# A change to a kernel

A Trainium2 kernel in raw Bass. Each change is traced through the code before it is run; then its result is given, and at the end why.

## The inputs

The reference program's inputs, by name, type and shape:

~~~text
L0_attn_x: float32 [4, 512, 256]
L0_attn_Wq: float32 [256, 512]
L0_attn_Wk: float32 [256, 128]
L0_attn_Wv: float32 [256, 128]
L0_attn_Wo: float32 [512, 256]
L0_attn_lambda_q1: float32 [16]
L0_attn_lambda_k1: float32 [16]
L0_attn_lambda_q2: float32 [16]
L0_attn_lambda_k2: float32 [16]
L0_attn_gn_w: float32 [512]
L0_attn_gn_b: float32 [512]
L0_ffn_router_w: float32 [8, 256]
L0_ffn_w_gate_up: float32 [8, 256, 1024]
L0_ffn_w_down: float32 [8, 512, 256]
L0_ffn_shared_gate_up: float32 [256, 1024]
L0_ffn_shared_down: float32 [512, 256]
~~~

## The kernel

This version passes the check below. Parts that the changes do not touch are left out, as marked.

~~~python
from contextlib import ExitStack
import numpy as np
import concourse.bass as bass
from concourse import mybir
F32 = mybir.dt.float32
BF16 = mybir.dt.bfloat16
I32 = mybir.dt.int32
ALU = mybir.AluOpType
ACT = mybir.ActivationFunctionType
AX = mybir.AxisListType
P = 128
B, T, D = 4, 512, 256
H, KV, DH = 16, 4, 16
HS = 2 * H
DV = 2 * DH
QT = T // P
DC = D // P
# ... lines 18 to 22 left out
LAMBDA_INIT = 0.2
EPS = 1e-5
NEG = -1e30
BEGUN = 1
NP = 4
E, F = 8, 512
NTOK = B * QT
NROUTE = NTOK + E - 1
LOOPED = (NROUTE - 2) // 2
WUP = DC * 2 * F
# ... lines 33 to 46 stand in the diff
DIAG = [n for n, (qt, g, kt) in enumerate(STEPS) if kt == qt]
def banks(qt):
    per = max(1, QT // (qt + 1))
    return [list(range(i, i + per)) for i in range(0, HS, per)]
NBANK = [len(banks(qt)) for qt in range(QT)]
FIRST_ST = [min(n for n, s in enumerate(STEPS) if s[0] == qt) for qt in range(QT)]
# ... lines 53 to 59 left out
def bank_table(first):
    at = {}
    here = [(2, range(NBANK[2]), 0, 8), (3, range(NBANK[3]), 8, 20)] if first else \
           [(2, range(AHEAD, NBANK[2]), 0, 4), (3, range(NBANK[3]), 4, 19)]
    for back, rows in ((0, here), (-1, [(0, range(NBANK[0]), 24, 26), (1, range(NBANK[1]), 26, 30), (2, range(AHEAD), 30, 40)])):
        for qt, which, lo, hi in rows:
# ... lines 66 to 71 left out
TASKS = {n: [] for n in range(NSTEP)}
for _u in range(NUNIT - 1):
    _qt, _g = divmod(_u, KV)
    TASKS[FIRST_ST[_qt] + (_g + 1) * (_qt + 1) + 1].append(("norm", _u, 0))
TASKS[8].append(("mt", 2, 0))
# ... lines 77 to 86 stand in the diff
TASKS[27].append(("top", 0, 1))
TASKS[27].append(("gate", 0, 1))
# ... lines 89 to 102 stand in the diff
    return [t for t in TASKS[n] if t[2] == 0 or (t[2] < 0 and ahead) or (t[2] > 0 and post and (ahead or t[:2] not in SHARED))]
def body_tasks(ahead, post):
# ... lines 105 to 109 left out
    return sum(is_near(t[0]) for t in tasks)
FIRST, TURN = HEAD + body_tasks(True, False), BOUNDARY + body_tasks(True, True)
NEAR_HEAD, NEAR_TURN = near_count(FIRST), near_count(TURN)
# ... lines 113 to 121 stand in the diff
PREP = [("cos", 0), ("sin", 0), ("even", 0), ("odd", 0), ("cos", 1), ("sin", 1), ("rest", 0), ("even", 1), ("odd", 1),
        ("cos", 2), ("low", 0), ("sin", 2), ("rest", 1), ("even", 2), ("odd", 2), ("low", 1), ("rest", 2), ("low", 2)]
# ... lines 124 to 131 left out
def build(nc, x, wqk, wv, wo, lams, gnw, gnb, cos_d, sin_d, ident_d, mask_d,
# ... lines 133 to 141 left out
    with ctx:
        def sb(name, shape, dt=F32):
            return ctx.enter_context(nc.sbuf_tensor(name, shape, dt))
        def sem(name):
            return ctx.enter_context(nc.semaphore(name))
# ... lines 147 to 163 left out
        att = mine.take(QT * H * DV).rearrange("p (q h d) -> p q h d", q=QT, h=H)
        dev = mine.take(QT * H * DV).rearrange("p (q h d) -> p q h d", q=QT, h=H)
# ... lines 166 to 171 stand in the diff
        vo = mine.take(QT * KV * 2 * DV).rearrange("p (t g d) -> p t g d", t=QT, g=KV)
        xin = mine.take(QT * D).rearrange("p (n d) -> p n d", n=QT)
        xT = mine.take(DC * T).rearrange("p (c t) -> p c t", c=DC)
        ol = mine.take(2 * T).rearrange("p (u t) -> p u t", u=2)
        xres = mine.take(QT * D).rearrange("p (n d) -> p n d", n=QT)
        tables = sb("tables", [P, 3584])
        mine = Place(tables)
        cos = mine.take(T)
        sin = mine.take(T)
        wqk_sb = mine.take(DC * 3 * 2 * P).rearrange("p (c a h m) -> p c a h m", c=DC, a=3, h=2)
        wo_sb = mine.take(4 * D).rearrange("p (c n) -> p c n", c=4)
# ... lines 183 to 200 left out
        tail_zT = att.rearrange("p q h d -> p (q h d)").rearrange("p (q r t) -> p q r t", q=QT, r=4)
        late_hidT = tables[:, 0:QT * T].rearrange("p (c t) -> p c t", c=F // P)
        late_silus = ol
# ... lines 204 to 211 stand in the diff
        mask = sb("mask", [P, P], BF16)
        before = sb("before", [P, P], BF16)
# ... lines 214 to 219 left out
        mneg = sb("mneg", [P, QT, HS])
        msplit = sb("msplit", [P, 2, P], BF16)
# ... lines 222 to 232 stand in the diff
        rstd = sb("rstd", [P, 2])
        halfneg = sb("halfneg", [P, 1])
        zT = sb("zT", [P, 4, P])
        y = sb("y", [P, 2, D])
        zero_row = y[:, 0]
        x2T = sb("x2T", [P, DC, T])
        x2 = sb("x2", [P, NTOK, D])
# ... lines 240 to 246 stand in the diff
        chosenb = sb("chosenb", [P, NTOK, E], BF16)
        tiles_n = sb("tiles_n", [P, E])
# ... lines 249 to 260 left out
        s_ps = ctx.enter_context(nc.psum_tensor("s_ps", [P, 2, T], F32))
        wide_ps = ctx.enter_context(nc.psum_tensor("wide_ps", [P, 4, T], F32))
        st_ps, far = wide_ps[:, 0:RING], wide_ps[:, RING]
        up_ps = wide_ps[:].rearrange("p (u h) t -> p u h t", u=2)
        pv_ps = ctx.enter_context(nc.psum_tensor("pv_ps", [P, T], F32))
        misc = ctx.enter_context(nc.psum_tensor("misc", [P, T], F32))
        consts_loaded = sem("consts_loaded")
# ... lines 268 to 275 left out
        xres_loaded = sem("xres_loaded")
# ... lines 277 to 289 left out
        far_done = sem("far_done")
# ... lines 291 to 302 left out
        summed = sem("summed")
        centred = sem("centred")
        squared = sem("squared")
        stats_taken = sem("stats_taken")
# ... lines 307 to 320 stand in the diff
        shared_loaded = sem("shared_loaded")
        experts_loaded = sem("experts_loaded")
        gate_exp = sem("gate_exp")
        top_found = sem("top_found")
# ... lines 325 to 333 left out
        tail_taken = sem("tail_taken")
# ... lines 335 to 348 left out
        hidT_done = sem("hidT_done")
        silu_done = sem("silu_done")
        hid_done = sem("hid_done")
        down_full = sem("down_full")
        down_done = sem("down_done")
# ... lines 354 to 419 left out
        def _(sp):
            def load_x(b):
                sp.dma_start(xin[:], x[b].rearrange("(n p) d -> p n d", p=P)).then_inc(x_loaded, 16)
            sp.dma_start(ident[:], ident_d).then_inc(ident_loaded, 16)
            load_x(0)
            sp.dma_start(wqk_sb[:], wqk.rearrange("(c p) a h m -> p c a h m", p=P)).then_inc(wqk_loaded, 16)
            sp.dma_start(cos[:], cos_d).then_inc(consts_loaded, 16)
            sp.dma_start(sin[:], sin_d).then_inc(consts_loaded, 16)
            sp.dma_start(mask_f[:], mask_d).then_inc(consts_loaded, 16)
            sp.dma_start(wv_sb[:], wv.rearrange("(c p) m -> p c m", p=P)).then_inc(consts_loaded, 16)
# ... lines 430 to 437 stand in the diff
            sp.dma_start(w_sh[:, WUP:WEXP].rearrange("p (c n) -> p c n", c=F // P), s_down.rearrange("(c p) n -> p c n", p=P)).then_inc(shared_loaded, 16)
            sp.dma_start(tokens[:], tokens_d).then_inc(tokens_ready, 16)
            sp.dma_start(slot_tokens, spare_d).then_inc(tokens_ready, 16)
            sp.wait_ge(zero_ready, 1)
            sp.dma_start(sorted_rows.rearrange("(n p) d -> p n d", p=P), zero_row.unsqueeze(1).to_broadcast([P, NROUTE, D])).then_inc(zeroed, 16)
# ... lines 443 to 464 left out
            def max_rows(b, qt, fills):
                sp.wait_ge(near_done, fills)
                sp.dma_start(mrows[b, qt], mT[:, qt % 2, :]).then_inc(max_stored, 16)
                sp.wait_ge(max_stored, (b * QT + qt + 1) * 16)
# ... lines 469 to 475 stand in the diff
                    w = w_exp[:, e * WEXP:(e + 1) * WEXP]
                    sp.dma_start(w[:, 0:WUP].rearrange("p (c n) -> p c n", c=DC), w_up[e].rearrange("(c p) n -> p c n", p=P)).then_inc(experts_loaded, 16)
                    sp.dma_start(w[:, WUP:WEXP].rearrange("p (c n) -> p c n", c=F // P), w_down[e].rearrange("(c p) n -> p c n", p=P)).then_inc(experts_loaded, 16)
            def store_gated(b):
                sp.wait_ge(gated_done, b + 1)
# ... lines 481 to 487 stand in the diff
                    sp.wait_ge(st_full, prep_slot(b, 1))
# ... lines 489 to 503 left out
                else:
                    sp.wait_ge(st_full, st_at(b, LAST_ST[1], 1))
# ... lines 506 to 511 stand in the diff
            for high in (True, False):
# ... lines 513 to 521 left out
            body(0, True, False)
# ... lines 523 to 529 stand in the diff
            sp.wait_ge(centred, B)
            for b in range(B - 1):
                if b == B - 2:
                    sp.wait_ge(y_var, B * QT)
                sp.dma_start(gated[b], gated_rows[b].rearrange("(n p) d -> p n d", p=P)).then_inc(gated_loaded, 16)
            def load_tile(i, pair, r):
                if not (isinstance(pair, int) and pair == 0):
                    sp.wait_ge(turned, i - 1)
                sp.dma_start(xe[:, r], sorted_rows[bass.ds(i * P, P), :]).then_inc(tile_loaded[r], 16)
# ... lines 539 to 561 left out
        def _(pe):
# ... lines 563 to 601 left out
            def task(name, arg, b):
# ... lines 603 to 607 left out
                if name in ("late_gate", "late_up"):
# ... lines 609 to 611 left out
                    for ch in range(DC):
                        at = ch * 2 * F + half * F + arg * P
                        last = nc.tensor.matmul(s_ps[:, half], w_sh[:, at:at + P], x2T[:, ch, :], start=(ch == 0), stop=(ch == DC - 1))
                    last.then_inc(late_full, 1)
                if name == "late_down":
                    if arg == 0:
                        pe.wait_ge(late_silu, F // P)
                        pe.wait_ge(late_hid, F // P)
                    if arg >= 2:
                        pe.wait_ge(late_added, arg - 1)
                    for fc in range(F // P):
                        last = nc.tensor.matmul(s_ps[:, arg % 2, 0:D], late_hidT[:, fc, arg * P:(arg + 1) * P],
# ... lines 624 to 632 stand in the diff
                    last.then_inc(tail_turned, 1)
                if name not in MISC_TASKS:
                    return
                here = misc if is_near(name) else far
# ... lines 637 to 640 left out
                else:
# ... lines 642 to 647 stand in the diff
                            last = nc.tensor.matmul(here[:, t * P:(t + 1) * P], xT[:, c, t * P:(t + 1) * P], wv_sb[:, c, :],
                                                    start=(c == 0), stop=(c == DC - 1))
                elif name == "mt":
                    pe.wait_ge(split_done, b * QT + arg + 1)
                    last = nc.tensor.transpose(here[:, 0:P // 2].bitcast(BF16), msplit[:, arg % 2, :], identb[:])
                elif name == "norm":
                    pe.wait_ge(pv_done, b * NUNIT + arg + 1)
# ... lines 655 to 680 stand in the diff
                                                start=(ch == 0), stop=(ch == DC - 1))
                elif name in ("shared_gate", "shared_up"):
                    at = (F if name == "shared_up" else 0) + arg * P
                    for ch in range(DC):
                        last = nc.tensor.matmul(here[:], w_sh[:, ch * 2 * F + at:ch * 2 * F + at + P], x2T[:, ch, :],
                                                start=(ch == 0), stop=(ch == DC - 1))
                elif name == "shared_down":
                    for fc in range(F // P):
                        last = nc.tensor.matmul(here[:, 0:D], shared_hidT[:, fc, arg * P:(arg + 1) * P], w_sh[:, WUP + fc * D:WUP + (fc + 1) * D],
                                                start=(fc == 0), stop=(fc == F // P - 1))
                last.then_inc(near_full if is_near(name) else far_full, 1)
# ... lines 692 to 714 left out
            def body(b, prep_next, post):
# ... lines 716 to 720 left out
                for n in range(NSTEP):
# ... lines 722 to 724 left out
                    for part in (0, 1):
# ... lines 726 to 729 left out
                        for qt, i, back in (now[:(len(now) + 1) // 2], now[(len(now) + 1) // 2:])[part]:
                            if i == 0:
                                await_stacks(b - back, qt)
# ... lines 733 to 736 left out
            def boundary(b):
                for name, arg, back in BOUNDARY:
                    task(name, arg, b - back)
            pe.wait_ge(ident_loaded, 16)
# ... lines 741 to 746 stand in the diff
            for b in range(1, B - 1):
# ... lines 748 to 754 left out
            pe.wait_ge(far_done, other.n)
# ... lines 756 to 758 left out
            for fc in range(F // P):
                for half, done in ((0, tail_silu), (1, tail_hid)):
                    if fc > 0:
                        pe.wait_ge(done, fc)
                    for ch in range(DC):
                        at = ch * 2 * F + half * F + fc * P
                        last = nc.tensor.matmul(s_ps[:, half], w_sh[:, at:at + P], x2T[:, ch, :], start=(ch == 0), stop=(ch == DC - 1))
# ... lines 766 to 833 left out
        def _(act):
# ... lines 835 to 839 left out
            def cast(nb, part, pair):
# ... lines 841 to 844 left out
                else:
                    act.wait_ge(prep_done, (nb - 1) * NPREP + PREP_DONE[("rest", pair)])
                    nc.scalar.copy(parts[:, pair, :, 1], raw_q(pair)).then_inc(mid_done, 1)
# ... lines 848 to 855 left out
            def task(name, arg, b):
                if name == "square":
# ... lines 858 to 864 stand in the diff
                        act.wait_ge(late_hid, arg - 1)
                    nc.scalar.activation(late_silus[:, arg % 2], s_ps[:, 0], ACT.Silu).then_inc(late_silu, 1)
                if name == "tail_turn":
                    act.wait_ge(tail_turned, arg + 1)
                    nc.scalar.copy(tail_zT[:, arg], st_ps[:, arg % RING].rearrange("p (r t) -> p r t", r=4)).then_inc(tail_taken, 1)
                if name == "top":
                    act.wait_ge(top_found, b + 1)
                    nc.scalar.activation(gate[:, 0], top_now[:], ACT.Exp, scale=-1.0).then_inc(gate_exp, 1)
                if name not in MISC_TASKS:
                    return
                v = (near if is_near(name) else other).next()
                if name == "shared_gate":
# ... lines 877 to 883 stand in the diff
                elif name == "turn":
                    act.wait_ge(far_full, v)
                    nc.scalar.copy(zT[:], far.rearrange("p (r t) -> p r t", r=4)).then_inc(far_done, 1)
                elif name == "retake":
                    act.wait_ge(far_full, v)
                    nc.scalar.copy(x2T[:, :, arg * P:(arg + 1) * P], far[:, 0:D].rearrange("p (c t) -> p c t", c=DC)).then_inc(far_done, 1)
# ... lines 890 to 926 left out
            for part, before_it, done in ((0, "odd", start_high), (1, "rest", start_mid)):
                for pair in START_CASTS:
                    act.wait_ge(*started((before_it, pair)))
                    nc.scalar.copy(parts[:, pair, :, part], raw_q(pair)).then_inc(done, 1)
            for pair in START_CASTS:
                act.wait_ge(*started(("low", pair)))
                store_parts(act, 0, pair, 1, 3)
            for name, arg, _ in HEAD:
                task(name, arg, 0)
            def boundary(b):
                for name, arg, back in BOUNDARY:
                    task(name, arg, b - back)
# ... lines 939 to 976 left out
            for g in range(4):
                act.wait_ge(final_shifted, g + 1)
                for t in range(g * 4, g * 4 + 4):
                    ins = nc.scalar.activation(x2[:, t], x2[:, t], ACT.Identity, scale=rstdf[:, t:t + 1], bias=shift[:, t:t + 1])
                ins.then_inc(final_done, 1)
        @block.gpsimd
        def _(pool):
            c = Chain(pool, pool_chain)
            def prep(b, op):
# ... lines 986 to 993 left out
                elif what == "even":
                    pool.wait_ge(prep_done, base + PREP_DONE[("sin", pair)])
                elif what == "rest":
                    pool.wait_ge(high_done, (b - 1) * 3 + pair + 1)
                elif what == "low":
                    pool.wait_ge(mid_done, (b - 1) * 3 + pair + 1)
# ... lines 1000 to 1015 stand in the diff
            def body(b, prep_next, post):
                for n in range(NSTEP):
                    qt, g, kt = STEPS[n]
                    if kt == qt:
                        pool.wait_ge(st_done, st_at(b, n, 1))
                        pool.sem_inc(exps_taken, 1)
# ... lines 1022 to 1031 left out
                for name, arg, back in tasks_at(NSTEP - 1, prep_next, post):
                    task(name, arg, b - back)
# ... lines 1034 to 1051 stand in the diff
            pool.wait_ge(gated_done, B)
            for t in range(NTOK):
# ... lines 1054 to 1079 left out
        def _(dve):
# ... lines 1081 to 1083 left out
            def maximum(qt, i):
                v = bank.next()
                rows = banks(qt)[i]
                dve.wait_ge(bank_full, v)
                w = (qt + 1) * P
                nc.vector.tensor_reduce(out=mneg[:, qt, rows[0]:rows[-1] + 1],
                                        in_=s_ps[:, (v - 1) % 2, 0:len(rows) * w].rearrange("p (r k) -> p r k", r=len(rows)),
                                        axis=AX.X, op=ALU.max, negate=True).then_inc(bank_done, 1)
                if i == NBANK[qt] - 1:
                    dve.wait_ge(bank_done, v)
# ... lines 1094 to 1100 stand in the diff
                if name in MISC_TASKS:
                    v = (near if is_near(name) else other).next()
# ... lines 1103 to 1107 left out
                elif name == "norm":
# ... lines 1109 to 1112 left out
                    nc.vector.tensor_tensor(o12[:], t[:, :, :, 0:DV], rl[:].unsqueeze(3).to_broadcast([P, 4, 2, DV]), ALU.mult).then_inc(near_done, 1)
                    dve.wait_ge(near_done, v)
# ... lines 1115 to 1122 stand in the diff
                    for qt in range(QT):
                        ins = nc.vector.tensor_tensor(dev[:, qt], att[:, qt], mean, ALU.subtract)
                        if qt == QT - 2:
                            c.link(ins)
                        if qt == QT - 1:
                            ins.then_inc(far_done, 1)
# ... lines 1129 to 1146 stand in the diff
                    dve.sem_inc(stats_taken, 1)
                    c.link(nc.vector.bn_aggr(mv[:, arg % 2], st6[:]))
# ... lines 1149 to 1163 stand in the diff
                    nc.vector.tensor_tensor(late_hidT[:, arg], late_silus[:, arg % 2], s_ps[:, 1], ALU.mult).then_inc(late_hid, 1)
                elif name == "late_down":
# ... lines 1166 to 1194 stand in the diff
                    for qt, i, back in banks_at(b, n):
                        maximum(qt, i)
                    for name, arg, back in tasks_at(n, ahead, post):
                        task(name, arg, b - back, ahead)
# ... lines 1199 to 1205 stand in the diff
            c.link(nc.vector.memset(onesb[:], 1.0))
            c.link(nc.vector.memset(msplit[:, :, 2 * HS:P], 0.0))
# ... lines 1208 to 1210 left out
            dve.wait_ge(consts_loaded, NCONST * 16)
            nc.vector.tensor_copy(identb[:], ident[:]).then_inc(consts_ready, 1)
# ... lines 1213 to 1215 left out
            nc.vector.tensor_reduce(out=lams2[:], in_=lamp[:], axis=AX.X, op=ALU.add).then_inc(lam_summed, 1)
            dve.wait_ge(lam_exp, 1)
            c.link(nc.vector.tensor_tensor(neglam[:], lame[:, 1:2], lame[:, 0:1], ALU.subtract))
            nc.vector.tensor_scalar(neglam[:], neglam[:], -LAMBDA_INIT, None, ALU.add).then_inc(lam_ready, 1)
            start_prepare(dve, nc.vector, START_DVE, start_dve, att[:].rearrange("p q h d -> p (q h d)").rearrange("p (a h t) -> p a h t", a=2, h=2))
# ... lines 1221 to 1240 stand in the diff
            c.link(nc.vector.tensor_tensor(is_top[:], logits[:], top[:].unsqueeze(2).to_broadcast(tok), ALU.is_equal))
            c.link(nc.vector.tensor_scalar(is_top[:], is_top[:], -float(E), float(E), ALU.mult, ALU.add))
# ... lines 1243 to 1315 left out
            for g in range(4):
# ... lines 1317 to 1327 left out
                for t in range(g * 4, g * 4 + 4):
                    ins = nc.vector.bn_aggr(mvf[:, t], st6f[:, t])
# ... lines 1330 to 1334 left out
def kernel(**inputs):
# ... lines 1336 to 1343 left out
    cos = np.repeat(np.cos(angle.astype(np.float64)).T.astype(np.float32), 16, axis=0)
    sin = np.repeat(np.sin(angle.astype(np.float64)).T.astype(np.float32), 16, axis=0)
    i = np.arange(P)
# ... lines 1347 to 1353 stand in the diff
        "tokens_d": (np.arange(NTOK)[None, :] * P + i[:, None]).astype(np.int32),
        "spare_d": (NTOK * P + np.arange(NROUTE * P))[:, None].astype(np.int32),
# ... lines 1356 to 1365 left out
~~~

## The check

Each version is built for the chip and then run in the instruction-level simulator with its race detector on. The run must end, and the outputs must be finite and agree with the reference within bounds. A version can fail by a data race, a semaphore race, a deadlock, NaN or inf, wrong values, a read of memory that it has not written, or a refusal by the build. The simulator fills memory that was never written with NaN and refuses most reads of bytes that still belong to an earlier tile.

## Change 1, to the kernel above

~~~diff
--- before.py
+++ after.py
@@ -33,14 +33,11 @@
 WEXP = WUP + F // P * D
 class Chain:
     def __init__(self, eng, sem):
-        self.eng, self.sem, self.n, self.turns = eng, sem, 0, 0
+        self.eng, self.sem, self.n = eng, sem, 0
     def link(self, ins):
         self.n += 1
         ins.then_inc(self.sem, 1)
-        self.eng.wait_ge(self.sem, self.turns + self.n)
-    def turn(self, head, per, done):
-        assert self.n in (head, head + per), (self.n, head, per)
-        self.n, self.turns = head, done * per
+        self.eng.wait_ge(self.sem, self.n)
 STEPS = [(qt, g, kt) for qt in range(QT) for g in range(KV) for kt in range(qt + 1)]
 NSTEP = len(STEPS)
 NUNIT = QT * KV
@@ -77,10 +74,16 @@
 TASKS[20].append(("mt", 3, 0))
 TASKS[26].append(("mt", 0, -1))
 TASKS[30].append(("mt", 1, -1))
-PER_TILE = ("affine", "turn", "project", "x2", "retake", "logits")
+PER_TILE = ("turn", "project", "x2", "retake", "logits")
 SHARED = [(name, fc) for fc in range(F // P) for name in ("shared_gate", "shared_up")] + [("shared_down", t) for t in range(QT)]
-for _n, _name in ((0, "sum"), (1, "mean"), (2, "square"), (3, "sum_squares"), (4, "var")):
-    TASKS[_n].append((_name, 0, 1))
+for _qt in range(QT - 1):
+    TASKS[FIRST_ST[_qt + 1] + 2].append(("sum", _qt, 0))
+TASKS[0].append(("mean", 0, 1))
+TASKS[1].append(("square", 0, 1))
+TASKS[2].extend([("sum_squares", 0, 1), ("sum_squares", 1, 1)])
+TASKS[3].extend([("sum_squares", 2, 1), ("sum_squares", 3, 1)])
+TASKS[4].append(("var", 0, 1))
+TASKS[36].append(("residual", 0, 0))
 for _qt in range(QT):
     for _i, _name in enumerate(PER_TILE):
         TASKS[6 + 5 * _qt + _i].append((_name, _qt, 1))
@@ -89,14 +92,14 @@
 for _i, (_name, _arg) in enumerate(SHARED):
     TASKS[28 + _i].append((_name, _arg, 1))
 HEAD = [("v", 0, 0), ("banks", (0, 0, 8), 0), ("mt", 0, 0), ("banks", (1, 0, 16), 0), ("mt", 1, 0)]
-BOUNDARY = [("v", 0, 0), ("norm", NUNIT - 1, 1)]
+BOUNDARY = [("v", 0, 0), ("norm", NUNIT - 1, 1), ("sum", QT - 1, 1)]
 TAIL = [(_name, _arg, 1 if _name.startswith("late") else 0) for _name, _arg in (
-    ("norm", NUNIT - 1), ("sum", 0), ("late_gate", 0), ("late_up", 0), ("mean", 0), ("late_gate", 1), ("square", 0), ("late_up", 1),
-    ("late_gate", 2), ("sum_squares", 0), ("late_up", 2), ("var", 0), ("late_gate", 3), ("late_up", 3),
-    ("affine", 0), ("tail_turn", 0), ("affine", 1), ("tail_turn", 1), ("tail_project", 0), ("affine", 2), ("tail_turn", 2), ("x2", 0),
-    ("tail_project", 1), ("retake", 0), ("affine", 3), ("tail_turn", 3), ("late_down", 0), ("logits", 0), ("x2", 1), ("tail_project", 2),
-    ("retake", 1), ("late_down", 1), ("logits", 1), ("x2", 2), ("tail_project", 3), ("retake", 2), ("late_down", 2), ("logits", 2),
-    ("x2", 3), ("late_down", 3), ("retake", 3), ("logits", 3), ("top", 0), ("gate", 0))]
+    ("norm", NUNIT - 1), ("sum", QT - 1), ("late_gate", 0), ("late_up", 0), ("mean", 0), ("late_gate", 1), ("late_up", 1), ("square", 0),
+    ("tail_turn", 0), ("tail_turn", 1), ("tail_turn", 2), ("sum_squares", 0), ("sum_squares", 1), ("sum_squares", 2), ("sum_squares", 3),
+    ("late_gate", 2), ("late_up", 2), ("var", 0), ("tail_turn", 3), ("late_gate", 3), ("late_up", 3),
+    ("tail_project", 0), ("late_down", 0), ("tail_project", 1), ("x2", 0), ("retake", 0), ("late_down", 1), ("tail_project", 2), ("x2", 1),
+    ("logits", 0), ("retake", 1), ("late_down", 2), ("tail_project", 3), ("x2", 2), ("logits", 1), ("retake", 2), ("late_down", 3),
+    ("x2", 3), ("logits", 2), ("retake", 3), ("logits", 3), ("top", 0), ("gate", 0))]
 MISC_TASKS = ("v", "mt", "norm", "mean", "var", "turn", "project", "tail_project", "retake", "logits",
               "shared_gate", "shared_up", "shared_down")
 def tasks_at(n, ahead, post):
@@ -113,9 +116,6 @@
 RING = 3
 ST_HEAD, ST_PREP = 8, 8
 ST_TURN = ST_PREP + 2 * NSTEP
-LINKS = {"norm": 2, "mean": 1, "project": 2, "gate": 2}
-POOL_TURN = 2 + QT
-DVE_TURN = sum(LINKS.get(t[0], 0) for t in TURN) + QT
 def turned_maxima(b, qt, back):
     tasks, before = (FIRST, 0) if b == 0 else (TURN, NEAR_HEAD + (b - 1) * NEAR_TURN)
     return before + near_count(tasks[:tasks.index(("mt", qt, back)) + 1])
@@ -166,6 +166,7 @@
         sq = mine.take(QT * H * DV).rearrange("p (q h d) -> p q h d", q=QT, h=H)
         rot = sq.rearrange("p q h d -> p (q h d)").rearrange("p (a h t) -> p a h t", a=2, h=2)
         gated_out = sq[:, 0:2].rearrange("p q h d -> p (q h d)").rearrange("p (n d) -> p n d", n=QT)
+        square_row = sq[:, 0]
         shared_silu = sq[:, 2].rearrange("p h d -> p (h d)")
         tail_silus = sq[:, 2:4].rearrange("p q h d -> p q (h d)")
         shared_hidT = dev.rearrange("p q h d -> p (q h d)").rearrange("p (c t) -> p c t", c=F // P)
@@ -204,8 +205,10 @@
         wv_sb = sb("wv_sb", [P, DC, P])
         w_sh = sb("w_sh", [P, WEXP])
         router_sb = sb("router_sb", [P, DC, E])
-        gw = sb("gw", [P, 2 * H * DH])
-        gb = sb("gb", [P, 2 * H * DH])
+        gw = sb("gw", [P, 4])
+        gb = sb("gb", [P, 4])
+        gb_wo = sb("gb_wo", [P, D])
+        wo_now = sb("wo_now", [P, 4, D])
         ident = sb("ident", [P, P])
         identb = sb("identb", [P, P], BF16)
         mask_f = sb("mask_f", [P, P])
@@ -222,11 +225,11 @@
         mT = sb("mT", [2 * HS, 2, P], BF16)
         rl = sb("rl", [P, 4, 2])
         o12 = sb("o12", [P, 4, 2, DV])
-        head_tot = sb("head_tot", [P, H])
-        head_sq = sb("head_sq", [P, H])
-        head_var = sb("head_var", [P, H])
-        head_rstd = sb("head_rstd", [P, H])
-        scale_row = sb("scale_row", [P, H, DV])
+        head_tot = sb("head_tot", [P, QT, H])
+        head_sq = sb("head_sq", [P, QT, H])
+        head_sum = sb("head_sum", [P, H])
+        head_var = sb("head_var", [P, 4])
+        head_scale = sb("head_scale", [P, 4])
         averager = sb("averager", [P, P])
         st6 = sb("st6", [P, 6])
         mv = sb("mv", [P, 2, 2])
@@ -240,7 +243,6 @@
         logits = sb("logits", [P, NTOK, E])
         counts = sb("counts", [P, E + NTOK + NROUTE])
         top = sb("top", [P, NTOK])
-        logits_now = sb("logits_now", [P, QT, E])
         top_now = sb("top_now", [P, QT])
         gate = sb("gate", [P, 2, QT])
         first = sb("first", [P, NTOK])
@@ -307,14 +309,17 @@
         exps_taken = sem("exps_taken")
         squares_summed = sem("squares_summed")
         att_var = sem("att_var")
-        scaled = sem("scaled")
         scale_ready = sem("scale_ready")
+        wo_scaled = sem("wo_scaled")
+        xres_ready = sem("xres_ready")
+        bias_full = sem("bias_full")
+        bias_ready = sem("bias_ready")
+        shared_tanh = sem("shared_tanh")
         y_var = sem("y_var")
         y_rstd = sem("y_rstd")
         x2_done = sem("x2_done")
         gated_stored = sem("gated_stored")
         gated_loaded = sem("gated_loaded")
-        x2_kept = sem("x2_kept")
         stored = sem("stored")
         zeroed = sem("zeroed")
         zero_ready = sem("zero_ready")
@@ -430,8 +435,8 @@
             sp.dma_start(wo_sb[:], wo.rearrange("(c p) m -> p c m", p=P)).then_inc(consts_loaded, 16)
             for i, v in enumerate(lams):
                 sp.dma_start(lamv[:, i, :], v.unsqueeze(0).to_broadcast([P, DH])).then_inc(consts_loaded, 16)
-            sp.dma_start(gw[:], gnw.unsqueeze(0).to_broadcast([P, T])).then_inc(consts_loaded, 16)
-            sp.dma_start(gb[:], gnb.unsqueeze(0).to_broadcast([P, T])).then_inc(consts_loaded, 16)
+            sp.dma_start(gw[:], gnw).then_inc(consts_loaded, 16)
+            sp.dma_start(gb[:], gnb).then_inc(consts_loaded, 16)
             sp.dma_start(router_sb[:], router.rearrange("(c p) e -> p c e", p=P)).then_inc(consts_loaded, 16)
             sp.dma_start(counts[:], counts_d.unsqueeze(0).to_broadcast([P, E + NTOK + NROUTE])).then_inc(consts_loaded, 16)
             sp.dma_start(w_sh[:, 0:WUP].rearrange("p (c n) -> p c n", c=DC), s_up.rearrange("(c p) n -> p c n", p=P)).then_inc(shared_loaded, 16)
@@ -469,7 +474,8 @@
                 sp.dma_start(q_stack[KROWS:MROWS, qt, :, :],
                              mrows[b, qt].rearrange("(m r) t -> m r t", m=2)).then_inc(max_loaded[qt], 16)
             def load_residual(b):
-                sp.wait_ge(x2_done, BEGUN + b * QT)
+                if b > 0:
+                    sp.wait_ge(x2_done, b * QT)
                 sp.dma_start(xres[:], x[b].rearrange("(n p) d -> p n d", p=P)).then_inc(xres_loaded, 16)
             def load_experts(first, end):
                 for e in range(first, end):
@@ -481,7 +487,6 @@
                 sp.dma_start(gated_rows[b].rearrange("(n p) d -> p n d", p=P), gated_out[:]).then_inc(gated_stored, 16)
             def body(b, prep, post):
                 if post:
-                    load_residual(b - 1)
                     sp.wait_ge(st_full, st_at(b - 1, NSTEP - 1, 1))
                     load_q(b, 3, None)
                 if b + 2 < B:
@@ -506,6 +511,7 @@
                     load_experts(2, 3)
                     sp.wait_ge(st_full, st_at(b, LAST_ST[2], 1))
                     load_experts(3, 4)
+                load_residual(b)
             for k, pair in enumerate(START_CASTS):
                 sp.wait_ge(start_high, k + 1)
                 store_parts(sp, 0, pair, 0, 1, start_written)
@@ -523,7 +529,6 @@
             for b in range(1, B - 1):
                 body(b, True, True)
             body(B - 1, False, True)
-            load_residual(B - 1)
             sp.wait_ge(pv_step, B * NSTEP)
             load_experts(4, E)
             sp.wait_ge(gated_stored, (BEGUN + B - 1) * 16)
@@ -624,9 +629,10 @@
                                                 w_sh[:, WUP + fc * D:WUP + (fc + 1) * D], start=(fc == 0), stop=(fc == F // P - 1))
                     last.then_inc(late_full, 1)
                 if name == "tail_turn":
-                    pe.wait_ge(scaled, b * QT + arg + 1)
                     if arg >= RING:
                         pe.wait_ge(tail_taken, arg - RING + 1)
+                    if arg == 0:
+                        pe.wait_ge(centred, b + 1)
                     for r in range(4):
                         last = nc.tensor.transpose(st_ps[:, arg % RING, r * P:(r + 1) * P],
                                                    dev[:, arg].rearrange("p h d -> p (h d)")[:, r * P:(r + 1) * P], ident[:])
@@ -642,6 +648,8 @@
                     v = other.next()
                     if v > 1:
                         pe.wait_ge(far_done, v - 1)
+                    else:
+                        pe.wait_ge(bias_ready, 2)
                 if name == "v":
                     for t in range(QT):
                         for c in range(DC):
@@ -655,26 +663,30 @@
                     for r in range(4):
                         last = nc.tensor.transpose(here[:, r * P:(r + 1) * P], ol[:, arg % 2, r * P:(r + 1) * P], ident[:])
                 elif name == "mean":
-                    pe.wait_ge(summed, b + 1)
-                    last = nc.tensor.matmul(here[:, 0:H], averager[:], head_tot[:], start=True, stop=True)
+                    pe.wait_ge(summed, (b + 1) * QT)
+                    for qt in range(QT):
+                        last = nc.tensor.matmul(here[:, 0:H], averager[:], head_tot[:, qt], start=(qt == 0), stop=(qt == QT - 1))
                 elif name == "var":
                     pe.wait_ge(squares_summed, b + 1)
-                    last = nc.tensor.matmul(here[:, 0:H], averager[:], head_sq[:], start=True, stop=True)
+                    for r in range(4):
+                        last = nc.tensor.matmul(here[:, r:r + 1], square_row.rearrange("p h d -> p (h d)")[:, r * P:(r + 1) * P],
+                                                averager[:, 0:1], start=True, stop=True)
                 elif name == "turn":
-                    pe.wait_ge(scaled, b * QT + arg + 1)
+                    pe.wait_ge(centred, b + 1)
                     for r in range(4):
                         last = nc.tensor.transpose(here[:, r * P:(r + 1) * P], dev[:, arg].rearrange("p h d -> p (h d)")[:, r * P:(r + 1) * P], ident[:])
-                elif name == "project":
+                elif name in ("project", "tail_project"):
+                    if arg == 0:
+                        pe.wait_ge(wo_scaled, b + 1)
+                    if name == "tail_project":
+                        pe.wait_ge(tail_taken, arg + 1)
                     for r in range(4):
-                        last = nc.tensor.matmul(here[:, 0:D], zT[:, r, :], wo_sb[:, r, :], start=(r == 0), stop=(r == 3))
-                elif name == "tail_project":
-                    pe.wait_ge(tail_taken, arg + 1)
-                    for r in range(4):
-                        last = nc.tensor.matmul(here[:, 0:D], tail_zT[:, arg, r, :], wo_sb[:, r, :], start=(r == 0), stop=(r == 3))
+                        last = nc.tensor.matmul(here[:, 0:D], zT[:, r, :] if name == "project" else tail_zT[:, arg, r, :], wo_now[:, r, :],
+                                                start=(r == 0), stop=(r == 3))
                 elif name == "retake":
-                    pe.wait_ge(x2_done, BEGUN + b * QT + arg + 1)
+                    pe.wait_ge(x2_done, b * QT + arg + 1)
                     for ch in range(DC):
-                        last = nc.tensor.transpose(here[:, ch * P:(ch + 1) * P], y[:, arg % 2, ch * P:(ch + 1) * P], ident[:])
+                        last = nc.tensor.transpose(here[:, ch * P:(ch + 1) * P], x2[:, b * QT + arg, ch * P:(ch + 1) * P], ident[:])
                 elif name == "logits":
                     for ch in range(DC):
                         last = nc.tensor.matmul(here[:, 0:E], x2T[:, ch, arg * P:(arg + 1) * P], router_sb[:, ch, :],
@@ -741,6 +753,10 @@
             prep(None)
             pe.wait_ge(consts_loaded, NCONST * 16)
             pe.wait_ge(consts_ready, 2)
+            pe.wait_ge(bias_ready, 1)
+            for r in range(4):
+                last = nc.tensor.matmul(far[:, 0:D], gb[:, r:r + 1].to_broadcast([P, P]), wo_sb[:, r, :], start=(r == 0), stop=(r == 3))
+            last.then_inc(bias_full, 1)
             for name, arg, _ in HEAD:
                 task(name, arg, 0)
             body(0, True, False)
@@ -858,7 +874,13 @@
                     act.wait_ge(centred, b + 1)
                     if not (isinstance(b, int) and b == 0):
                         act.wait_ge(gated_stored, (BEGUN + b) * 16)
-                    nc.scalar.activation(sq[:], dev[:], ACT.Square).then_inc(squared, 1)
+                    for qt in range(QT):
+                        nc.scalar.activation(sq[:, qt], dev[:, qt], ACT.Square).then_inc(squared, 1)
+                if name == "var":
+                    act.wait_ge(scale_ready, b + 1)
+                    for r in range(4):
+                        ins = nc.scalar.activation(wo_now[:, r], wo_sb[:, r], ACT.Copy, scale=head_scale[:, r:r + 1])
+                    ins.then_inc(wo_scaled, 1)
                 if name == "late_gate":
                     act.wait_ge(late_full, 2 * arg + 1)
                     if arg >= 2:
@@ -877,7 +899,7 @@
                     if arg == 0:
                         act.wait_ge(gated_done, b + 1)
                     act.wait_ge(far_full, v)
-                    nc.scalar.activation(shared_silu, far, ACT.Silu).then_inc(far_done, 1)
+                    nc.scalar.activation(shared_silu, far, ACT.Tanh, scale=0.5).then_inc(shared_tanh, 1)
                 if name == "v":
                     act.wait_ge(near_full, v)
                     nc.scalar.copy(vo[:, :, :, 0:DV], misc[:].rearrange("p (t g d) -> p t g d", t=QT, g=KV)).then_inc(near_done, 1)
@@ -1000,16 +1022,13 @@
                 ins = prepare(nc.gpsimd, what, pair, rot)
                 ins.then_inc(prep_done, 1)
             def task(name, arg, b):
-                if name == "var":
+                if name == "residual":
+                    pool.wait_ge(xres_loaded, (b + 1) * 16)
+                    nc.gpsimd.tensor_tensor(xres[:], xres[:], gb_wo[:].unsqueeze(1).to_broadcast([P, QT, D]), ALU.add).then_inc(xres_ready, 1)
+                elif name == "var":
                     pool.wait_ge(att_var, b + 1)
-                    c.link(nc.gpsimd.tensor_tensor(head_rstd[:], head_var[:], halfneg[:].to_broadcast([P, H]), ALU.pow))
-                    c.link(nc.gpsimd.tensor_tensor(scale_row[:], gw[:].rearrange("p (h d) -> p h d", h=H),
-                                                   head_rstd[:].unsqueeze(2).to_broadcast([P, H, DV]), ALU.mult))
-                    pool.sem_inc(scale_ready, 1)
-                elif name == "affine":
-                    z = dev[:, arg].rearrange("p h d -> p (h d)")
-                    c.link(nc.gpsimd.tensor_tensor(z, z, scale_row[:].rearrange("p h d -> p (h d)"), ALU.mult))
-                    nc.gpsimd.tensor_tensor(z, z, gb[:], ALU.add).then_inc(scaled, 1)
+                    c.link(nc.gpsimd.tensor_tensor(head_scale[:], head_var[:], halfneg[:].to_broadcast([P, 4]), ALU.pow))
+                    nc.gpsimd.tensor_tensor(head_scale[:], head_scale[:], gw[:], ALU.mult).then_inc(scale_ready, 1)
                 elif name in ("project", "tail_project"):
                     pool.wait_ge(y_var, b * QT + arg + 1)
                     nc.gpsimd.tensor_tensor(rstd[:, arg % 2:arg % 2 + 1], mv[:, arg % 2, 1:2], halfneg[:], ALU.pow).then_inc(y_rstd, 1)
@@ -1034,18 +1053,14 @@
             c.link(nc.gpsimd.memset(halfneg[:], -0.5))
             pool.wait_ge(consts_loaded, NCONST * 16)
             c.link(nc.gpsimd.tensor_scalar(gw[:], gw[:], 1.0 - LAMBDA_INIT, None, ALU.mult))
-            c.link(nc.gpsimd.tensor_scalar(gb[:], gb[:], 1.0 - LAMBDA_INIT, None, ALU.mult))
+            nc.gpsimd.tensor_scalar(gb[:], gb[:], 1.0 - LAMBDA_INIT, None, ALU.mult).then_inc(bias_ready, 1)
             start_prepare(pool, nc.gpsimd, START_POOL, start_pool, rot)
             body(0, True, False)
-            head = c.n
             for b in range(1, B - 1):
-                c.turn(head, POOL_TURN, b - 1)
                 body(b, True, True)
-            c.turn(head, POOL_TURN, B - 2)
             body(B - 1, False, True)
             for name, arg, back in TAIL:
-                if name != "affine":
-                    task(name, arg, B - 1 - back)
+                task(name, arg, B - 1 - back)
             pool.wait_ge(zeroed, 16)
             pool.wait_ge(slots_done, 1)
             pool.wait_ge(gated_loaded, (B - 1) * 16)
@@ -1094,7 +1109,7 @@
                     c.link(nc.vector.tensor_copy(msplit[:, qt % 2, 0:HS], mneg[:, qt]))
                     nc.vector.tensor_tensor(msplit[:, qt % 2, HS:2 * HS], mneg[:, qt], msplit[:, qt % 2, 0:HS],
                                             ALU.subtract).then_inc(split_done, 1)
-            def task(name, arg, b, ahead=False, last_batch=False):
+            def task(name, arg, b, ahead=False):
                 if name == "banks":
                     for i in range(arg[1], arg[2]):
                         maximum(arg[0], i)
@@ -1115,8 +1130,9 @@
                     c.link(nc.vector.scalar_tensor_tensor(att[:, qt, g * 4:g * 4 + 4, :], o12[:, :, 1], neglam[:], o12[:, :, 0],
                                                           ALU.mult, ALU.add))
                 elif name == "sum":
-                    nc.vector.tensor_reduce(out=head_tot[:], in_=att[:].rearrange("p q h d -> p h q d"), axis=AX.XY,
-                                            op=ALU.add).then_inc(summed, 1)
+                    if b > 0:
+                        dve.wait_ge(centred, b)
+                    nc.vector.tensor_reduce(out=head_tot[:, arg], in_=att[:, arg], axis=AX.X, op=ALU.add).then_inc(summed, 1)
                 elif name == "mean":
                     dve.wait_ge(far_full, v)
                     mean = far[:, 0:H].unsqueeze(2).to_broadcast([P, H, DV])
@@ -1129,18 +1145,21 @@
                     dve.wait_ge(far_done, v)
                     dve.sem_inc(centred, 1)
                 elif name == "sum_squares":
-                    dve.wait_ge(squared, b + 1)
-                    nc.vector.tensor_reduce(out=head_sq[:], in_=sq[:].rearrange("p q h d -> p h q d"), axis=AX.XY,
-                                            op=ALU.add).then_inc(squares_summed, 1)
+                    dve.wait_ge(squared, b * QT + arg + 1)
+                    ins = nc.vector.tensor_reduce(out=head_sq[:, arg], in_=sq[:, arg], axis=AX.X, op=ALU.add)
+                    if arg == QT - 1:
+                        c.link(ins)
+                        c.link(nc.vector.tensor_reduce(out=head_sum[:], in_=head_sq[:].rearrange("p q h -> p h q"), axis=AX.X, op=ALU.add))
+                        nc.vector.tensor_copy(square_row, head_sum[:].unsqueeze(2).to_broadcast([P, H, DV])).then_inc(squares_summed, 1)
                 elif name == "var":
                     dve.wait_ge(far_full, v)
-                    nc.vector.tensor_scalar(head_var[:], far[:, 0:H], EPS, None, ALU.add).then_inc(far_done, 1)
+                    nc.vector.tensor_scalar(head_var[:], far[:, 0:4], EPS, None, ALU.add).then_inc(far_done, 1)
                     dve.wait_ge(far_done, v)
                     dve.sem_inc(att_var, 1)
                 elif name in ("project", "tail_project"):
                     dve.wait_ge(far_full, v)
                     if arg == 0:
-                        dve.wait_ge(xres_loaded, (b + 1) * 16)
+                        dve.wait_ge(xres_ready, b + 1)
                     nc.vector.tensor_tensor(y[:, arg % 2], far[:, 0:D], xres[:, arg], ALU.add).then_inc(far_done, 1)
                     dve.wait_ge(far_done, v)
                     c.link(nc.vector.bn_stats(st6[:], y[:, arg % 2]))
@@ -1149,15 +1168,11 @@
                     nc.vector.tensor_scalar(mv[:, arg % 2, 1:2], mv[:, arg % 2, 1:2], EPS, None, ALU.add).then_inc(y_var, 1)
                 elif name == "x2":
                     dve.wait_ge(y_rstd, b * QT + arg + 1)
-                    nc.vector.tensor_scalar(x2[:, bass.ds(b * QT + arg, 1), :], y[:, arg % 2:arg % 2 + 1], mv[:, arg % 2, 0:1],
-                                            rstd[:, arg % 2:arg % 2 + 1], ALU.subtract, ALU.mult).then_inc(x2_kept, 1)
-                    dve.wait_ge(x2_kept, b * QT + arg + 1)
-                    nc.vector.tensor_scalar(y[:, arg % 2], y[:, arg % 2], mv[:, arg % 2, 0:1],
+                    nc.vector.tensor_scalar(x2[:, b * QT + arg], y[:, arg % 2], mv[:, arg % 2, 0:1],
                                             rstd[:, arg % 2:arg % 2 + 1], ALU.subtract, ALU.mult).then_inc(x2_done, 1)
                 elif name == "logits":
                     dve.wait_ge(far_full, v)
-                    nc.vector.tensor_copy(logits_now[:, arg], far[:, 0:E])
-                    nc.vector.tensor_copy(logits[:, bass.ds(b * QT + arg, 1), :], far[:, 0:E].unsqueeze(1)).then_inc(far_done, 1)
+                    nc.vector.tensor_copy(logits[:, b * QT + arg], far[:, 0:E]).then_inc(far_done, 1)
                 elif name == "late_up":
                     dve.wait_ge(late_full, 2 * arg + 2)
                     dve.wait_ge(late_silu, arg + 1)
@@ -1166,29 +1181,26 @@
                     dve.wait_ge(late_full, 2 * (F // P) + arg + 1)
                     rows = x2[:, b * QT + arg]
                     nc.vector.tensor_tensor(rows, rows, s_ps[:, arg % 2, 0:D], ALU.add).then_inc(late_added, 1)
-                elif name == "affine" and last_batch:
-                    if arg == 0:
-                        dve.wait_ge(scale_ready, B)
-                    z = dev[:, arg].rearrange("p h d -> p (h d)")
-                    c.link(nc.vector.tensor_tensor(z, z, scale_row[:].rearrange("p h d -> p (h d)"), ALU.mult))
-                    nc.vector.tensor_tensor(z, z, gb[:], ALU.add).then_inc(scaled, 1)
+                elif name == "shared_gate":
+                    dve.wait_ge(shared_tanh, b * (F // P) + arg + 1)
+                    nc.vector.scalar_tensor_tensor(shared_silu, shared_silu, 1.0, far, ALU.add, ALU.mult).then_inc(far_done, 1)
                 elif name == "shared_up":
                     dve.wait_ge(far_full, v)
-                    nc.vector.tensor_tensor(shared_hidT[:, arg], shared_silu, far[:], ALU.mult).then_inc(far_done, 1)
+                    nc.vector.scalar_tensor_tensor(shared_hidT[:, arg], shared_silu, 0.5, far, ALU.mult, ALU.mult).then_inc(far_done, 1)
                 elif name == "shared_down":
                     dve.wait_ge(far_full, v)
-                    rows = x2[:, bass.ds(b * QT + arg, 1), :]
-                    nc.vector.tensor_tensor(rows, rows, far[:, 0:D].unsqueeze(1), ALU.add).then_inc(far_done, 1)
+                    rows = x2[:, b * QT + arg]
+                    nc.vector.tensor_tensor(rows, rows, far[:, 0:D], ALU.add).then_inc(far_done, 1)
                 elif name == "top":
                     dve.wait_ge(far_done, other.n)
-                    nc.vector.tensor_reduce(out=top_now[:], in_=logits_now[:], axis=AX.X, op=ALU.max).then_inc(top_found, 1)
+                    nc.vector.tensor_reduce(out=top_now[:], in_=logits[:, b * QT:(b + 1) * QT], axis=AX.X, op=ALU.max).then_inc(top_found, 1)
                 elif name == "gate":
                     dve.wait_ge(gate_exp, b + 1)
                     c.link(nc.vector.tensor_scalar(gate[:, 0], gate[:, 0], 1.0, None, ALU.add))
                     c.link(nc.vector.reciprocal(gate[:, 1], gate[:, 0]))
                     if ahead:
                         dve.wait_ge(prep_done, (b + 2) * NPREP)
-                    nc.vector.tensor_tensor(gated_out[:], x2[:, bass.ds(b * QT, QT), :], gate[:, 1].unsqueeze(2).to_broadcast([P, QT, D]),
+                    nc.vector.tensor_tensor(gated_out[:], x2[:, b * QT:(b + 1) * QT], gate[:, 1].unsqueeze(2).to_broadcast([P, QT, D]),
                                             ALU.mult).then_inc(gated_done, 1)
             def body(b, ahead, post):
                 for n in range(NSTEP):
@@ -1199,7 +1211,7 @@
             def boundary(b):
                 for name, arg, back in BOUNDARY:
                     task(name, arg, b - back)
-            for begun in (x2_done, hid_done, hidT_done, down_done):
+            for begun in (hid_done, hidT_done, down_done):
                 dve.sem_inc(begun, BEGUN)
             dve.sem_inc(gated_stored, BEGUN * 16)
             nc.vector.memset(zero_row, 0.0).then_inc(zero_ready, 1)
@@ -1221,20 +1233,17 @@
             for name, arg, _ in HEAD:
                 task(name, arg, 0)
             body(0, True, False)
-            head = c.n
             dve.wait_ge(zeroed, 16)
             for b in range(1, B - 1):
-                c.turn(head, DVE_TURN, b - 1)
                 boundary(b)
                 body(b, True, True)
-            c.turn(head, DVE_TURN, B - 2)
             boundary(B - 1)
             body(B - 1, False, True)
             for name, arg, back in TAIL:
-                task(name, arg, B - 1 - back, last_batch=True)
+                task(name, arg, B - 1 - back)
             dve.wait_ge(near_done, near.n)
             dve.wait_ge(far_done, other.n)
-            dve.wait_ge(x2_kept, NTOK)
+            dve.wait_ge(x2_done, NTOK)
             tok = [P, NTOK, E]
             expert = counts[:, 0:E].unsqueeze(1).to_broadcast(tok)
             c.link(nc.vector.tensor_reduce(out=top[:], in_=logits[:], axis=AX.X, op=ALU.max))
@@ -1347,7 +1356,7 @@
     arrays = {
         "x": a["attn_x"], "wqk": np.ascontiguousarray(np.concatenate([wq, wk], axis=1)), "wv": a["attn_Wv"], "wo": a["attn_Wo"],
         "lq1": a["attn_lambda_q1"], "lk1": a["attn_lambda_k1"], "lq2": a["attn_lambda_q2"], "lk2": a["attn_lambda_k2"],
-        "gnw": a["attn_gn_w"], "gnb": a["attn_gn_b"], "cos_d": np.ascontiguousarray(cos), "sin_d": np.ascontiguousarray(sin),
+        "gnw": np.ascontiguousarray(a["attn_gn_w"].reshape(4, P).T), "gnb": np.ascontiguousarray(a["attn_gn_b"].reshape(4, P).T), "cos_d": np.ascontiguousarray(cos), "sin_d": np.ascontiguousarray(sin),
         "ident_d": np.eye(P, dtype=np.float32), "mask_d": np.where(i[None, :] > i[:, None], NEG, 0.0).astype(np.float32),
         "router": np.ascontiguousarray(a["ffn_router_w"].T), "w_up": a["ffn_w_gate_up"], "w_down": a["ffn_w_down"],
         "s_up": a["ffn_shared_gate_up"], "s_down": a["ffn_shared_down"],
~~~

### Trace

1. The diff by hunk.
- `Chain` loses `turn`.
- The `TASKS` tables: `sum` per query tile, four `sum_squares`, a new `residual` at step 36, `affine` gone; `BOUNDARY` gains a `sum` and `TAIL` is reordered.
- `LINKS`, `POOL_TURN`, `DVE_TURN` removed.
- Buffers: `square_row`, `gw`/`gb` now [P, 4], new `gb_wo`, `wo_now`, reshaped head statistics, `logits_now` gone.
- Semaphores: `scaled`, `x2_kept` out; `wo_scaled`, `xres_ready`, `bias_full`, `bias_ready`, `shared_tanh` in.
- SP: loads of `gw`, `gb`, and `load_residual` moved to the end of a body.
- PE: `tail_turn`, a first-use wait on `bias_ready`, `mean`, `var`, `turn`, projections, `retake`, and a bias matmul into `far`.
- ACT: four squares, scaling of `wo_now`, Tanh for the shared gate.
- Pool: `residual`, `var`, the scaled `gb`, no `affine`.
- DVE: `sum`, `sum_squares`, `var`, `project`, `x2`, `logits`, `shared_gate`, `shared_up`, `shared_down`, `top`, `gate`; start and end.
- Host: `gnw`, `gnb` transposed.

2. `Chain`. Without `turn`, `link` waits for `self.n`, one more per link. The old form reset n to head and added `turns`. With Python loops over `b` the plain count equals the number of increments. DVE `sum_squares` links two instructions only at arg 3, and each still counts one. Closed by `self.n += 1`.

3. Sums and mean. Does `sum` overwrite `head_tot` before the mean matmul reads it? `sum` of batch b waits `centred >= b`, which follows `far_full` of the mean of batch b-1. `FIRST_ST` is 0, 4, 12, 24, so sums 0, 1, 2 sit at steps 6, 14, 26. Norm for unit 3 (qt 0, g 3) is at 0 + 4·1 + 1 = 5, before 6; unit 7 is at 4 + 4·2 + 1 = 13, before 14; unit 11 is at 12 + 12 + 1 = 25, before 26. Each norm's last `att` write is a `c.link`, so it has landed. The mean waits `summed >= (b + 1) * 4`, and four sums per batch give 4, 8, 12, 16. That agrees.

4. Squares. ACT raises `squared` by 4 per batch, and DVE waits 4b + arg + 1. `square_row` is `sq[:, 0]`; the four waits precede its write, and the read of `sq[:, 0]` by the first reduction is ordered by the last links: VectorE waits for their increments, which sit on later instructions of its own queue, and the Trainium skill describes that queue as strict FIFO (PSUM page). The overwrite therefore follows that read, behind the waits of the links.

5. Variance. With `averager[:, 0:1]` moving (N = 1) and `square_row` chunk r stationary, the output is [128, 1] in column r. Row m holds the head variance of channel r·128 + m. `gw` is reshaped (4, P).T, the same channel layout. Four `start=True` groups share a bank in disjoint columns, and each is a single matmul, so clearing has_written bits does no harm. `head_scale` becomes gw·rstd and scales the rows of `wo_sb`, which is the right axis.

6. Shared gate. tanh(g/2) plus 1, times g, times 0.5·up equals silu(g)·up. `shared_tanh` counts 4 per batch, and `far` is read by ACT and then DVE in order. The values agree.

7. Bias: who raises `bias_ready` and who writes `gb_wo`? Pool issues `nc.gpsimd.tensor_scalar(gb[:], ...).then_inc(bias_ready, 1)`, giving 1. PE waits `bias_ready >= 1`, accumulates four matmuls of `gb` and `wo_sb` into `far[:, 0:D]`, and issues `last.then_inc(bias_full, 1)`. The next act should be a copy from `far` to `gb_wo`.

8. The diff is searched for that copy. `bias_full` occurs at its creation and at PE's increment, with no wait. `gb_wo` occurs at its creation and as an input of Pool's `residual`. `bias_ready` has one increment, Pool's. All three names are new, so no unchanged, left-out line can name them. Hunk offsets agree as well: the ACT hunks go from +16 to +22, Pool opens at +22 and ends at +15, DVE opens at +15; nothing is inserted between them.

9. What does PE then meet? For a task outside the near set: `v = other.next()`, `if v > 1: ... else: pe.wait_ge(bias_ready, 2)`. HEAD and body 0 use `v`, `banks`, `mt` and `norm`, while the post tasks have back = 1 and are skipped when post is False. The first `other` task is `mean` at step 0 of body 1, with v = 1. The semaphore stands at 1 and stays there. PE stops.

10. Consequences of the stop. DVE's `mean` waits `far_full >= 1`, which PE never raises. ACT's `square` waits `centred >= 1`, never raised. SP, near its end, waits `centred >= B`. The run cannot end on any schedule.

11. The other side of the same gap. `residual` runs at step 36 of body 0 on Pool: it waits `xres_loaded >= 16`, raised by `load_residual(0)`, and adds `gb_wo`, which is unwritten and so NaN. The result lies in `xres`, whose consumer is `project` with arg 0, step 8 of body 1 or later, behind the stopped PE. So the NaN sits in a staging buffer and reaches no output; if the simulator objects to the read itself, it would report that first.

12. Remaining places. `x2_done` loses BEGUN in creation, retake and `load_residual` alike: batch b's waits are 4b + arg + 1 and 4b. `load_residual(b)` for b > 0 waits for x2 of batch b-1, whose `project` reads precede it. `top` reads `logits` after `far_done >= other.n`.

13. Weighing. The algebra and most counts hold. The missing copy leaves two certain effects: a read of unwritten `gb_wo` at the end of batch 0 and a PE wait for 2 on a semaphore that reaches only 1. The wait stops the run whatever the simulator makes of the unwritten operand, so a hang is the forecast, with the unwritten read as the nearest alternative.

Verdict before the run: it deadlocks (chance of passing: 2 in 100).

### Result

The version read memory that it had not written, or went out of bounds.

~~~text
RuntimeError: Attempt to read data for sbuf tensor gb_wo (id: 14) accessed memory that's uninitialized
~~~

## Trying a fix

Step 8 found the absent copy, and step 11 the read that the message names: sbuf tensor gb_wo (id: 14), uninitialized at Pool's `residual`. A repair can evacuate `far[:, 0:D]` after `bias_full`, raise `bias_ready` to 2, and make Pool wait for 2.

~~~diff
--- before.py
+++ after.py
@@ -1024,4 +1024,5 @@
             def task(name, arg, b):
                 if name == "residual":
+                    pool.wait_ge(bias_ready, 2)
                     pool.wait_ge(xres_loaded, (b + 1) * 16)
                     nc.gpsimd.tensor_tensor(xres[:], xres[:], gb_wo[:].unsqueeze(1).to_broadcast([P, QT, D]), ALU.add).then_inc(xres_ready, 1)
@@ -1231,4 +1232,6 @@
             nc.vector.tensor_scalar(neglam[:], neglam[:], -LAMBDA_INIT, None, ALU.add).then_inc(lam_ready, 1)
             start_prepare(dve, nc.vector, START_DVE, start_dve, att[:].rearrange("p q h d -> p (q h d)").rearrange("p (a h t) -> p a h t", a=2, h=2))
+            dve.wait_ge(bias_full, 1)
+            nc.vector.tensor_copy(gb_wo[:], far[:, 0:D]).then_inc(bias_ready, 1)
             for name, arg, _ in HEAD:
                 task(name, arg, 0)
~~~

Pool's 1 leads to PE's matmuls, `bias_full`, the VectorE copy and only then 2, so both waits for 2 are met and the increments are ordered. PE issues the bias matmuls before its HEAD, so the new VectorE wait should close no cycle. The remaining risk is a fault in batch 1 or later, which the early stop hid, or a left-out use of `far` during start-up; both seem less likely than a pass. Chance of passing: 83 in 100.

The patched version passed the check.

The run confirms that the copy and the two waits for 2 suffice in the simulator; the patched version was not run on a chip. The patch cures the fault and takes back none of the change. VectorE now stands before its HEAD until PE's bias product is done, and PE issues that product before its own HEAD. No run tested Pool's added wait alone, so its need is not proven.

## Why change 1 failed

The deciding rule is the check's refusal of a read of memory that was never written. The change gives `gb_wo` a reader, Pool's `residual`, and no writer. Before the change no such buffer existed: `gb` came by DMA behind `consts_loaded`, and `affine` added it to `dev`.

A chip would be harmed (not run). Stale bytes would enter `xres`, and PE would never get past its wait for 2 on `bias_ready`. The debugging page of the Trainium skill lists unsatisfiable semaphore waits as a cause of hangs.

The trace in hindsight. Step 13 went wrong. Steps 7, 8 and 11 had the missing copy and the unwritten read, yet step 13 says "The wait stops the run whatever the simulator makes of the unwritten operand". Step 11 had left open "if the simulator objects to the read itself", although the check states that a read of unwritten memory fails a version.

The order was printed too. `residual` has back 0 and its task waits for nothing but `xres_loaded`, so it runs in body 0. `("mean", 0, 1)` needs `post` and first runs in body 1. A PE that stops there does not hold Pool back from its read, and a deadlock shows only when nothing can proceed, so the read is met first.

Step 11 also puts `project` with arg 0 at step 8. `TASKS[6 + 5 * _qt + _i]` with the new `PER_TILE` gives 6 + 0 + 1 = 7.

The second fault, PE's wait for 2, is real in the failing version, though its run ended before it could show. In the patched version VectorE's copy supplies the missing increment.

To carry over. When a change adds a buffer filled through PSUM, find the copy that writes it and the wait that its reader makes. If a missing copy both starves a wait and leaves the buffer unwritten, place both events by batch and step: a stuck engine does not by itself stop another from reading first.
